# A change to a kernel

A Trainium2 kernel in Tile. Each change is traced through the code before it is run; then its result is given, and at the end why.

## The inputs

From the reference program:

~~~python
kernel_name = 'mk_decoder_preln_d1_seqx_r4_af1ab0'
~~~

The reference program's inputs, by name, type and shape:

~~~text
x: float32 [2, 512, 1024]
ctx_4096: float32 [2, 1024, 1024]
L0_attn_w_qkv: float32 [1536, 1024]
L0_attn_b_qkv: float32 [1536]
L0_attn_w_o: float32 [1024, 1024]
L0_attn_b_o: float32 [1024]
L0_xattn_x1_scale: float32 [1]
L0_xattn_x1_zp: float32 [1]
L0_xattn_x2_scale: float32 [1]
L0_xattn_x2_zp: float32 [1]
L0_ffn_W_org: float32 [1024, 1024]
L0_ffn_lora_down: float32 [8, 1024, 64]
L0_ffn_lora_up: float32 [8, 64, 1024]
L0_ffn_lora_keys: float32 [8, 128]
L0_ffn_Wq: float32 [128, 1024]
~~~

## The kernel

This version passes the check below.

~~~python
import heapq
import math
from contextlib import ExitStack
import concourse.bass as bass
import concourse.tile as tile
from concourse import mybir
from concourse.masks import make_identity
from concourse._compat import with_exitstack
F32 = mybir.dt.float32
BF16 = mybir.dt.bfloat16
AF = mybir.ActivationFunctionType
ALU = mybir.AluOpType
AX = mybir.AxisListType
P = 128
B, S, D = 2, 512, 1024
NH, NKV, HD = 32, 8, 32
CTX = 1024
E, R = 8, 64
KD = 128
NT = S // P
NK = D // P
NC = NH * HD // P
KV = NKV * HD
EPS = 1e-5
QMIN, QMAX = 0.0, 255.0
ROUND = 1.5 * 2.0**23
MASKED = -1e20
BIG = 3.0e38
HALF = 128.0
IN_ORDER = {
    getattr(mybir.EngineType, n) for n in ('PE', 'DVE', 'Activation', 'Pool')
}
RING = 12
SLOT_S = (1.3, 1.9, 2.5, 3.1)
SLOT_T = (2.2, 0.7, 0.5, 0.2)
FILL_1 = 131.0
FILL_2 = 165.0
@with_exitstack
def kernel_body(
    ctx: ExitStack,
    tc: tile.TileContext,
    x: bass.AP,
    cx: bass.AP,
    wqT: bass.AP,
    wkvT: bass.AP,
    bqk: bass.AP,
    bv: bass.AP,
    woT: bass.AP,
    bo: bass.AP,
    qp: bass.AP,
    worgT: bass.AP,
    down: bass.AP,
    up: bass.AP,
    keysT: bass.AP,
    wqfT: bass.AP,
    cos: bass.AP,
    sin: bass.AP,
    out: bass.AP,
):
    nc = tc.nc
    ctx.enter_context(tc.manual_schedule(engines=IN_ORDER))
    stack = ctx.enter_context(ExitStack())
    pool = lambda name, bufs, on=stack, **kw: on.enter_context(tc.tile_pool(name=name, bufs=bufs, **kw))
    PSUM = bass.MemoryType.PSUM
    const = pool("const", 1)
    ring = pool("ring", RING)
    act = pool("act", 3)
    xres = pool("xres", 1)
    xnp = pool("xn", 2)
    small = pool("small", 2)
    ps_mm = pool("ps_mm", 3, space=PSUM)
    attn = ExitStack()
    kvp = pool("kv", 2, attn)
    qtp = pool("qt", 8, attn)
    rope = pool("rope", 2, attn)
    ptp = pool("pt", 1, attn)
    msp = pool("ms", 3, attn)
    ps_sc = pool("ps_sc", 1, attn, space=PSUM)
    ps_pv = pool("ps_pv", 1, attn, space=PSUM)
    def constant(shape, name, dtype=F32):
        return const.tile(shape, dtype, tag=name, name=name)
    def load_x(dst, i):
        nc.sync.dma_start(dst, x[i * P : (i + 1) * P, :])
    xt = [xres.tile([P, D], F32, tag=f"x{t}", name=f"x0_{t}") for t in range(NT)]
    for t in range(NT):
        load_x(xt[t], t)
    bqk_sb = constant([P, NC + 2], "bqk_sb")
    nc.scalar.dma_start(bqk_sb, bqk)
    bv_sb = constant([P, KV], "bv_sb")
    nc.scalar.dma_start(bv_sb, bv.broadcast_to([P, KV]))
    cos_sb = constant([P, S], "cos_sb")
    nc.scalar.dma_start(cos_sb, cos)
    sin_sb = constant([P, S], "sin_sb")
    nc.scalar.dma_start(sin_sb, sin)
    qp_sb = constant([P, 4], "qp_sb")
    nc.scalar.dma_start(qp_sb, qp.broadcast_to([P, 4]))
    keys_sb = constant([P, E], "keys_sb")
    nc.scalar.dma_start(keys_sb, keysT)
    ident = constant([P, P], "ident")
    make_identity(nc, ident)
    identb = constant([P, P], "identb", BF16)
    nc.vector.tensor_copy(identb, ident)
    ones = constant([P, P], "ones")
    nc.gpsimd.memset(ones, 1.0)
    onesb = constant([P, P], "onesb", BF16)
    nc.gpsimd.memset(onesb, 1.0)
    power = constant([P, 1], "power")
    nc.gpsimd.memset(power, -0.5)
    mask = constant([P, S], "mask", BF16)
    nc.gpsimd.memset(mask, 0.0)
    nc.gpsimd.affine_select(
        out=mask[:, S - P :],
        in_=mask[:, S - P :],
        compare_op=ALU.is_ge,
        fill=MASKED,
        base=0,
        pattern=[[-1, P]],
        channel_multiplier=1,
    )
    spread = constant([P, P], "spread", BF16)
    nc.gpsimd.memset(spread, 1.0)
    for sign, base in ((1, -3), (-1, 5)):
        nc.gpsimd.affine_select(
            out=spread,
            in_=spread,
            compare_op=ALU.is_ge,
            fill=0.0,
            base=base,
            pattern=[[-32 * sign, 4], [0, 32]],
            channel_multiplier=sign,
        )
    terms = []
    for i in range(2):
        m = constant([P, NT, 4, 32], f"terms{i}", BF16)
        nc.gpsimd.memset(m, 0.0)
        terms.append(m)
    inv_s = constant([P, 2], "inv_s")
    nc.vector.reciprocal(inv_s[:, 0:1], qp_sb[:, 0:1])
    nc.vector.reciprocal(inv_s[:, 1:2], qp_sb[:, 2:3])
    z_off = constant([P, 2], "z_off")
    for w in range(2):
        nc.vector.tensor_scalar(
            z_off[:, w : w + 1], qp_sb[:, 2 * w + 1 : 2 * w + 2], -1.0, HALF, ALU.mult, ALU.add
        )
    s12 = constant([P, 1], "s12")
    nc.vector.tensor_tensor(s12, qp_sb[:, 0:1], qp_sb[:, 2:3], ALU.mult)
    zs = constant([P, 2], "zs")
    nc.vector.tensor_scalar(zs, z_off, s12, None, ALU.mult)
    zz = constant([P, 1], "zz")
    nc.vector.tensor_scalar(zz, z_off[:, 0:1], zs[:, 1:2], float(CTX), ALU.mult, ALU.mult)
    def load_tiles(src, name, cols, per, width):
        rows = src.shape[0]
        tiles = []
        for j in range(rows // P // per):
            w = ring.tile([P, per, width], F32, tag="w", name=f"{name}{j}")
            nc.sync.dma_start(
                w, src[j * per * P : (j + 1) * per * P, cols].rearrange("(c p) n -> p c n", p=P)
            )
            tiles.append(w)
        return lambda k: tiles[k // per][:, k % per, :]
    def load_rows(src, name):
        n = src.shape[1]
        return load_tiles(src, name, slice(0, n), 1024 // n, n)
    turn = [0]
    def evacuate(dst, src):
        turn[0] += 1
        if turn[0] % 2 and "x1" in done:
            nc.scalar.copy(dst, src)
        else:
            nc.vector.tensor_copy(dst, src)
    def moments(src, name):
        st = small.tile([P, 2, 6], F32, tag="bnst", name=f"st_{name}")
        for h in range(2):
            nc.vector.bn_stats(st[:, h, :], src[:, h * 512 : (h + 1) * 512])
        mv = small.tile([P, 2], F32, tag="mv", name=f"mv_{name}")
        nc.vector.bn_aggr(mv, st.rearrange("p a b -> p (a b)"))
        rstd = small.tile([P, 1], F32, tag="rstd", name=f"rstd_{name}")
        nc.vector.tensor_scalar(rstd, mv[:, 1:2], EPS, None, ALU.add)
        nc.gpsimd.tensor_tensor(rstd, rstd, power, ALU.pow)
        return mv[:, 0:1], rstd
    def normal(dst, src, mean, rstd):
        nc.vector.tensor_scalar(dst, src, mean, rstd, ALU.subtract, ALU.mult)
    def transpose_f32(dst, t, src, name):
        for g in range(NK // 4):
            ps = ps_mm.tile([P, 4, P], F32, tag="mm", name=f"tr_{name}_{g}")
            for j in range(4):
                k = 4 * g + j
                nc.tensor.transpose(ps[:, j, :], src[:, k * P : (k + 1) * P], ident)
                yield 0.11
            evacuate(dst[:, 4 * g : 4 * g + 4, t * P : (t + 1) * P], ps)
    now = [0.0]
    count = [0]
    due = []
    done = set()
    def after(us, fn):
        count[0] += 1
        heapq.heappush(due, (now[0] + us, count[0], fn))
    def tick(us):
        now[0] += us
        while due and due[0][0] <= now[0]:
            heapq.heappop(due)[2]()
    def settle():
        while due:
            heapq.heappop(due)[2]()
    queue = []
    credit = [0.0]
    at = [0]
    def step():
        key, gen = queue[0]
        try:
            us = next(gen)
            credit[0] -= us
            tick(us)
        except StopIteration:
            queue.pop(0)
            if key[0] != "q" and key[0] != "k":
                done.add(key)
    def may_start():
        key = queue[0][0]
        if key == ("post", 0):
            return at[0] > NC
        return key[0] != "q" or key[1] < at[0] + NC - 1
    def fill(us):
        credit[0] += us
        while queue and credit[0] > 0 and may_start():
            step()
    def need(key):
        while key not in done:
            if any(k == key for k, _ in queue):
                step()
            else:
                heapq.heappop(due)[2]()
    side = []
    free = [False]
    def piece(fn, key=None):
        side.append((fn, key))
        if free[0]:
            side_work(1)
    def side_work(n):
        for _ in range(n):
            if side:
                fn, key = side.pop(0)
                fn()
                if key:
                    done.add(key)
    def force(key):
        while key not in done:
            side_work(1)
    swap = [i ^ 1 for i in range(32)]
    xT, kTs, vs, qTs = {}, {}, {}, {}
    def rotate(dst, ps, bias_col, key):
        name = "_".join(map(str, key))
        raw = rope.tile([P, S], F32, tag="raw", name=f"raw_{name}")
        nc.scalar.activation(raw, ps, AF.Identity, bias=bqk_sb[:, bias_col : bias_col + 1])
        def turn_pairs():
            sh = rope.tile([P, S], F32, tag="sh", name=f"sh_{name}", bufs=1)
            nc.vector.stream_shuffle(sh, raw, swap)
            nc.gpsimd.tensor_tensor(raw, raw, cos_sb, ALU.mult)
            nc.vector.tensor_tensor(sh, sh, sin_sb, ALU.mult)
            def add():
                nc.vector.tensor_tensor(dst, raw, sh, ALU.add)
                done.add(key)
            after(2.2, add)
        after(0.9, turn_pairs)
    def g_project(dst, b, w, bias_col, key):
        ps = ps_mm.tile([P, S], F32, tag="mm", name="pj_" + "_".join(map(str, key)))
        for k in range(NK):
            nc.tensor.matmul(ps, w(k), xT[b][:, k, :], start=(k == 0), stop=(k == NK - 1))
            yield 0.86
        rotate(dst, ps, bias_col, key)
    def g_k(b):
        kTs[b] = kvp.tile([P, 2, S], F32, tag="kT", name=f"kT{b}")
        for c in range(2):
            yield from g_project(kTs[b][:, c, :], b, wk[c], NC + c, ("k", b, c))
    def g_q(b, c):
        qTs[b, c] = qtp.tile([P, S], F32, tag="qT", name=f"qT{b}_{c}")
        yield from g_project(qTs[b, c], b, wq[c], c, ("q", b * NC + c))
    def g_v(b, tiles=range(NT)):
        if b not in vs:
            vs[b] = kvp.tile([P, NT, KV], F32, tag="v", name=f"v{b}")
        for t in tiles:
            ps = ps_mm.tile([P, KV], F32, tag="mm", name=f"v_{b}_{t}")
            for k in range(NK):
                nc.tensor.matmul(
                    ps, xT[b][:, k, t * P : (t + 1) * P], wv(k), start=(k == 0), stop=(k == NK - 1)
                )
                yield 0.43
            nc.vector.tensor_tensor(vs[b][:, t, :], ps, bv_sb, ALU.add)
    wvs = load_tiles(wkvT, "wv", slice(KV, 2 * KV), 4, KV)
    wv = wvs
    wk = [load_tiles(wkvT, f"wk{c}_", slice(c * P, (c + 1) * P), NK, P) for c in range(2)]
    wq = [load_tiles(wqT, f"wq{c}_", slice(c * P, (c + 1) * P), NK, P) for c in range(NC)]
    x1_raw = act.tile([P, NT, D], F32, tag="act", name="x1_raw")
    for t in range(NT):
        load_x(x1_raw[:, t, :], NT + t)
    def load_bo(name):
        t = xnp.tile([P, D], F32, tag="xn", name=name)
        nc.scalar.dma_start(t, bo.broadcast_to([P, D]))
        return t
    def run(gen):
        for us in gen:
            tick(us)
    xT[0] = act.tile([P, NK, S], F32, tag="act", name="xT0")
    for t in range(NT):
        xn = xnp.tile([P, D], F32, tag="xn", name=f"xn_a{t}")
        normal(xn, xt[t], *moments(xt[t], f"a{t}"))
        run(transpose_f32(xT[0], t, xn, f"a{t}"))
        run(g_v(0, [t]))
    run(g_k(0))
    bo_sb = load_bo("bo0")
    for t in range(NT):
        mean, rstd = moments(x1_raw[:, t, :], f"a{NT + t}")
        nc.gpsimd.tensor_tensor(xt[t], xt[t], bo_sb, ALU.add)
        normal(x1_raw[:, t, :], x1_raw[:, t, :], mean, rstd)
        if t % 2:
            run(g_q(0, t // 2))
    def g_x1():
        xT[1] = act.tile([P, NK, S], F32, tag="act", name="xT1")
        for t in range(NT):
            yield from transpose_f32(xT[1], t, x1_raw[:, t, :], f"a{NT + t}")
    scale = 1.0 / math.sqrt(HD)
    stats, mT, pts, pvs, oT = {}, {}, {}, {}, {}
    def row(s):
        return slice(32 * s, 32 * s + 32)
    def scores(g, t):
        b, c = divmod(g, NC)
        klen = (t + 1) * P
        if g not in stats:
            stats[g] = small.tile([P, NT, 4, 2], F32, tag="stats", name=f"stats{g}")
        sc = ps_sc.tile([P, 4, S], F32, tag="sc", name=f"sc{g}_{t}")
        for s in range(4):
            nc.tensor.matmul(
                sc[:, s, :klen],
                qTs[b, c][row(s), t * P : (t + 1) * P],
                kTs[b][row(s), c // 4, :klen],
                start=True,
                stop=True,
            )
        tick(0.2 + 0.86 * klen / S)
        for s in range(4):
            ms = msp.tile([P, S], F32, tag="ms", name=f"ms{g}_{t}_{s}")
            least = stats[g][:, t, s, 0:1]
            nc.vector.tensor_tensor_reduce(
                out=ms[:, :klen],
                in0=sc[:, s, :klen],
                in1=mask[:, S - klen :],
                scale=-scale,
                scalar=BIG,
                op0=ALU.add,
                op1=ALU.min,
                accum_out=least,
            )
            nc.scalar.activation(
                ms[:, :klen],
                ms[:, :klen],
                AF.Exp,
                bias=least,
                scale=-1.0,
                accum_out=stats[g][:, t, s, 1:2],
            )
    def split(g):
        st = stats.pop(g)
        nc.vector.reciprocal(st[:, :, :, 1], st[:, :, :, 1])
        nc.gpsimd.tensor_scalar(st[:, :, :, 0], st[:, :, :, 0], 1.0 / scale, None, ALU.mult)
        term = terms[g % 2][:, :, :, 0:6].rearrange("p t s (w i) -> p t s w i", i=3)
        nc.gpsimd.tensor_copy(term[..., 0], st)
        nc.gpsimd.tensor_tensor(st, st, term[..., 0], ALU.subtract)
        nc.gpsimd.tensor_copy(term[..., 1], st)
        nc.gpsimd.tensor_tensor(term[..., 2], st, term[..., 1], ALU.subtract)
    def turn_terms(g):
        ps = ps_mm.tile([P, NT, P], BF16, tag="mm", name=f"tm{g}")
        for t in range(NT):
            nc.tensor.transpose(
                ps[:, t, :], terms[g % 2][:, t, :, :].rearrange("p a b -> p (a b)"), identb
            )
        mT[g] = small.tile([P, S], BF16, tag="mT", name=f"mT{g}")
        nc.scalar.copy(mT[g], ps.rearrange("p a b -> p (a b)"))
        tick(0.3)
    def weights(g, kb):
        b, c = divmod(g, NC)
        n = S - kb * P
        sc = ps_sc.tile([P, 4, S], F32, tag="sc", name=f"st{g}_{kb}")
        for s in range(4):
            nc.tensor.matmul(
                sc[:, s, :n],
                kTs[b][row(s), c // 4, kb * P : (kb + 1) * P],
                qTs[b, c][row(s), kb * P :],
                start=True,
                stop=False,
            )
        for s in range(4):
            nc.tensor.matmul(
                sc[:, s, :n],
                onesb[32 * s : 32 * s + 3, :],
                mT[g][32 * s : 32 * s + 3, kb * P :],
                start=False,
                stop=True,
            )
        tick(0.2 + 1.1 * n / S)
        pt = ptp.tile([P, 4, n], F32, tag=f"pt{kb}", name=f"pt{g}_{kb}")
        nc.scalar.activation(pt, sc[:, :, :n], AF.Exp, scale=scale)
        nc.gpsimd.affine_select(
            out=pt[:, :, :P],
            in_=pt[:, :, :P],
            compare_op=ALU.is_ge,
            fill=0.0,
            base=0,
            pattern=[[0, 4], [1, P]],
            channel_multiplier=-1,
        )
        pts[g, kb] = pt
    def attend(g, kb):
        b, c = divmod(g, NC)
        if kb == 0:
            pvs[g] = ps_pv.tile([P, S], F32, tag="pv", name=f"pv{g}")
        pt = pts.pop((g, kb))
        for s in range(4):
            h = 4 * (c // 4) + s
            nc.tensor.matmul(
                pvs[g][row(s), kb * P :],
                vs[b][:, kb, h * HD : (h + 1) * HD],
                pt[:, s, :],
                start=(kb == 0),
                stop=(kb == NT - 1),
            )
        tick(0.3 + 0.86 * (S - kb * P) / S)
        if kb == NT - 1:
            if c == 0:
                oT[b] = act.tile([P, NC, S], F32, tag="act", name=f"oT{b}")
            inv = ps_mm.tile([P, S], F32, tag="mm", name=f"inv{g}")
            nc.tensor.matmul(inv, spread, mT.pop(g), start=True, stop=True)
            tick(0.3)
            inv_sb = small.tile([P, S], F32, tag="inv", name=f"inv_sb{g}", bufs=1)
            nc.scalar.copy(inv_sb, inv)
            pv = pvs.pop(g)
            after(0.8, lambda: nc.vector.tensor_tensor(oT[b][:, c, :], pv, inv_sb, ALU.mult))
    q1T, x3T, q2, corr, xs, hs = {}, {}, {}, {}, {}, {}
    row_sum = {}
    def load_ctx(b, on, width, dst):
        parts = [(k, c) for k in range(CTX // P) for c in range(0, D, width)]
        raws = {}
        def load(i):
            k, c = parts[i]
            raws[i] = on[0].tile([P, width], F32, tag=on[1], name=f"ctx{b}_{k}_{c}")
            nc.sync.dma_start(raws[i], cx[b][k * P : (k + 1) * P, c : c + width])
        def scaled(i):
            r = raws[i]
            nc.scalar.activation(r, r, AF.Identity, bias=qp_sb[:, 3:4], scale=inv_s[:, 1:2])
        def rounded(i):
            k, c = parts[i]
            if c == 0:
                q2[b, k] = dst(k)
            r = raws.pop(i)
            nc.vector.tensor_scalar(r, r, QMIN, QMAX, ALU.max, ALU.min)
            nc.vector.tensor_scalar(
                q2[b, k][:, c : c + width], r, ROUND, ROUND + HALF, ALU.add, ALU.subtract
            )
        def part(i):
            if i >= 2:
                rounded(i - 2)
            if 1 <= i <= len(parts):
                scaled(i - 1)
            if i < len(parts):
                load(i)
        return [lambda i=i: part(i) for i in range(len(parts) + 2)]
    def g_columns(b):
        corr[b] = const.tile([P, D], F32, tag="corr", name=f"corr{b}")
        for h in range(2):
            cols = slice(h * 512, (h + 1) * 512)
            ps = ps_mm.tile([P, 512], F32, tag="mm", name=f"cs{b}_{h}")
            for k in range(CTX // P):
                nc.tensor.matmul(
                    ps, onesb, q2[b, k][:, cols], start=(k == 0), stop=(k == CTX // P - 1)
                )
                yield 0.22
            nc.scalar.activation(corr[b][:, cols], ps, AF.Identity, scale=zs[:, 0:1])
    def g_tokens(b, t, h, terms_, name, how):
        cols = slice(h * 512, (h + 1) * 512)
        ps = ps_mm.tile([P, 512], F32, tag="mm", name=f"{name}{b}_{t}_{h}")
        for k, (l, r) in enumerate(terms_):
            nc.tensor.matmul(
                ps, l[:, t * P : (t + 1) * P], r[:, cols], start=(k == 0), stop=(k == len(terms_) - 1)
            )
            yield 0.22 if how == "ctx" else 0.86
        xh = xs[b][t][:, cols]
        if how == "ctx":
            nc.vector.scalar_tensor_tensor(xh, ps, s12, xh, ALU.mult, ALU.add)
        else:
            nc.vector.tensor_tensor(xh, xh, ps, ALU.add)
    a1 = {}
    def quantize_rows(b, t):
        name = f"b{b}_{t}"
        xi = xs[b][t]
        got = {}
        def begin():
            got["m"] = moments(xi, name)
        def scaled():
            mean, rstd = got["m"]
            nc.vector.tensor_scalar(rstd, rstd, inv_s[:, 0:1], None, ALU.mult)
            off = small.tile([P, 1], F32, tag="off", name=f"off_{name}")
            nc.vector.scalar_tensor_tensor(off, mean, rstd, qp_sb[:, 1:2], ALU.mult, ALU.subtract)
            got["x"] = xnp.tile([P, D], F32, tag="xn", name=f"xn_{name}")
            nc.vector.tensor_scalar(got["x"], xi, rstd, off, ALU.mult, ALU.subtract)
        def rounded():
            xn = got["x"]
            nc.vector.tensor_scalar(xn, xn, QMIN, QMAX, ALU.max, ALU.min)
            a = small.tile([P, D], BF16, tag="a1", name=f"a1_{name}")
            nc.vector.tensor_scalar(a, xn, ROUND, ROUND + HALF, ALU.add, ALU.subtract)
            a1[b, t] = a
            got["t"] = small.tile([P, 1], F32, tag="total", name=f"total_{name}")
            nc.scalar.activation(xn, a, AF.Copy, accum_out=got["t"])
        def corrected():
            total = got["t"]
            nc.vector.tensor_scalar(total, total, zs[:, 1:2], zz, ALU.mult, ALU.add)
            nc.vector.scalar_tensor_tensor(xi, xi, total, corr[b], ALU.add, ALU.add)
        piece(begin)
        piece(scaled)
        piece(rounded, ("a1", b, t))
        piece(corrected, ("corrected", b, t))
    def g_turn_a(b, t):
        force(("a1", b, t))
        if b not in q1T:
            q1T[b] = act.tile([P, NK, S], BF16, tag="act", name=f"q1T{b}")
        ps = ps_mm.tile([P, NK, P], BF16, tag="mm", name=f"ta{b}_{t}")
        for k in range(NK):
            nc.tensor.transpose(ps[:, k, :], a1[b, t][:, k * P : (k + 1) * P], identb)
            yield 0.06
        evacuate(q1T[b][:, :, t * P : (t + 1) * P], ps)
    x3 = {}
    def norm_rows(b, t):
        got = {}
        def begin():
            got["m"] = moments(xs[b][t], f"c{b}_{t}")
        def end():
            x3[b, t] = xnp.tile([P, D], F32, tag="xn", name=f"xn_c{b}_{t}")
            normal(x3[b, t], xs[b][t], *got["m"])
        piece(begin)
        piece(end, ("x3", b, t))
    xsums = {}
    def g_turn_x(b, t):
        force(("x3", b, t))
        if b not in x3T:
            x3T[b] = act.tile([P, NK, S], F32, tag="act", name=f"x3T{b}")
            xsums[b] = small.tile([P, NT, NK], F32, tag="xsums", name=f"xsums{b}")
        yield from transpose_f32(x3T[b], t, x3.pop((b, t)), f"c{b}_{t}")
        nc.vector.tensor_reduce(
            xsums[b][:, t, :], x3T[b][:, :, t * P : (t + 1) * P], AX.X, ALU.add
        )
    coefs = {}
    NE = E * R // P
    kscale = 1.0 / (S * math.sqrt(KD))
    def g_route(b, wqf):
        xsum = small.tile([P, NK], F32, tag="xsum", name=f"xsum{b}")
        nc.vector.tensor_reduce(xsum, xsums[b].rearrange("p t k -> p k t"), AX.X, ALU.add)
        psq = ps_mm.tile([P, 1], F32, tag="mm", name=f"psq{b}")
        for k in range(NK):
            nc.tensor.matmul(
                psq, wqf(k), xsum[:, k : k + 1], start=(k == 0), stop=(k == NK - 1)
            )
            yield 0.25
        qcol = small.tile([P, 1], F32, tag="qcol", name=f"qcol{b}")
        nc.vector.tensor_copy(qcol, psq)
        qrep = small.tile([P, P], F32, tag="qrep", name=f"qrep{b}", bufs=1)
        nc.vector.tensor_scalar(qrep, ones, qcol, None, ALU.mult)
        coefs[b] = qrep
    def g_route2(b):
        pss = ps_mm.tile([P, E], F32, tag="mm", name=f"pss{b}")
        nc.tensor.matmul(pss, coefs[b], keys_sb, start=True, stop=True)
        yield 0.3
        rmax = small.tile([P, 1], F32, tag="rmax", name=f"rmax{b}")
        nc.vector.tensor_reduce(rmax, pss, AX.X, ALU.max)
        nc.vector.tensor_scalar(rmax, rmax, -kscale, None, ALU.mult)
        ex = small.tile([P, E], F32, tag="ex", name=f"ex{b}")
        rden = small.tile([P, 1], F32, tag="rden", name=f"rden{b}")
        nc.scalar.activation(ex, pss, AF.Exp, bias=rmax, scale=kscale, accum_out=rden)
        nc.vector.reciprocal(rden, rden)
        coef = small.tile([P, NE], F32, tag="coef", name=f"coef{b}")
        pairs = ex.rearrange("p (j e) -> p j e", e=2)
        for e in range(2):
            half = slice(e * R, (e + 1) * R)
            nc.vector.tensor_scalar(
                coef[half, :], pairs[half, :, e], rden[half, :], None, ALU.mult
            )
        coefs[b] = coef
    def g_hidden(b, j, wdown):
        if j % 2 == 0:
            hs[b, j // 2] = ring.tile([P, 2, S], F32, tag="w", name=f"hs{b}_{j // 2}")
        ps = ps_mm.tile([P, S], F32, tag="mm", name=f"h{b}_{j}")
        for k in range(NK):
            nc.tensor.matmul(
                ps,
                wdown(k)[:, j * P : (j + 1) * P],
                x3T[b][:, k, :],
                start=(k == 0),
                stop=(k == NK - 1),
            )
            yield 0.86
        nc.scalar.activation(hs[b, j // 2][:, j % 2, :], ps, AF.Copy, scale=coefs[b][:, j : j + 1])
    def g_post(b, wo, last_loads):
        i0 = b * NT
        w = {}
        def both(t, terms_, name, how=""):
            for h in range(2):
                yield from g_tokens(b, t, h, terms_, name, how)
        def W(t):
            yield from both(t, [(oT[b][:, k, :], wo(k)) for k in range(NC)], "wo")
            quantize_rows(b, t)
        def C(t):
            yield from g_turn_a(b, t)
            force(("corrected", b, t))
            yield from both(t, [(q1T[b][:, k, :], q2[b, k]) for k in range(NK)], "ct", "ctx")
            norm_rows(b, t)
        def X(t):
            yield from g_turn_x(b, t)
        def B_(t):
            yield from both(t, [(x3T[b][:, k, :], w["org"](k)) for k in range(NK)], "wb")
        yield from g_columns(b)
        yield from W(0)
        yield from W(1)
        yield from W(2)
        yield from C(0)
        yield from W(3)
        w["org"] = load_rows(worgT, f"worg{b}_")
        yield from C(1)
        yield from X(0)
        yield from C(2)
        yield from B_(0)
        yield from C(3)
        wqf = load_rows(wqfT, f"wqf{b}_")
        wdown = load_rows(down, f"down{b}_")
        yield from X(1)
        for p in last_loads:
            piece(p)
        yield from B_(1)
        yield from X(2)
        yield from B_(2)
        yield from X(3)
        yield from g_route(b, wqf)
        yield from B_(3)
        yield from g_route2(b)
        wup = load_rows(up, f"up{b}_")
        for j in range(NE):
            yield from g_hidden(b, j, wdown)
        for t in range(NT):
            yield from both(
                t, [(hs[b, j // 2][:, j % 2, :], wup(j)) for j in range(NE)], "up"
            )
            nc.sync.dma_start(out[(i0 + t) * P : (i0 + t + 1) * P, :], xs[b][t])
    def q_work(i):
        return (("q", i), g_q(i // NC, i % NC))
    queue += [q_work(2), ("x1", g_x1()), q_work(3), ("v1", g_v(1)), ("k1", g_k(1))]
    queue += [q_work(i) for i in range(4, B * NC)]
    q2_0, q2_1 = [], []
    def into_0(k):
        if k % 2 == 0:
            q2_0.append(ring.tile([P, 2, D], BF16, tag="w", name=f"q2_0_{k // 2}"))
        return q2_0[k // 2][:, k % 2, :]
    def into_1(k):
        if not q2_1:
            q2_1.append(act.tile([P, CTX // P, D], BF16, tag="act", name="q2_1"))
        return q2_1[0][:, k, :]
    ctx_0 = load_ctx(0, (xnp, "xn"), D, into_0)
    ctx_1 = load_ctx(1, (rope, "raw"), D // 2, into_1)
    last = B * NC
    first = sum(SLOT_S) + NC * (sum(SLOT_S) + sum(SLOT_T)) + SLOT_S[-1]
    second = NC * (sum(SLOT_S) + sum(SLOT_T)) - 2 * SLOT_S[-1]
    rate = FILL_1 / first
    for g in range(last + 1):
        at[0] = g
        if g == NC:
            need(("k", 1, 1))
        for j in range(NT):
            t = NT - 1 - j
            if g < last:
                if j == 0:
                    need(("q", min(g + 1, last - 1)))
                scores(g, t)
            if j == 0 and g:
                if g >= 2:
                    attend(g - 2, NT - 1)
                fill(rate * SLOT_S[t] / 2)
                turn_terms(g - 1)
                if g == NC + 1:
                    rate = FILL_2 / second
                fill(rate * SLOT_S[t] / 2)
            else:
                fill(rate * SLOT_S[t])
            if g:
                weights(g - 1, j)
                side_work(1 + (len(side) > 3))
                if j:
                    attend(g - 1, j - 1)
                fill(rate * SLOT_T[j])
        if g < last:
            split(g)
        if g == 3:
            for p in ctx_0:
                piece(p)
        if g == NC - 1:
            wo_0 = load_rows(woT, "wo0_")
            xs[0] = xt
            queue.append((("post", 0), g_post(0, wo_0, ctx_1)))
    attend(last - 1, NT - 1)
    settle()
    side_work(len(side))
    attn.close()
    free[0] = True
    tail = pool("tail", 13)
    xs[1] = []
    bo_sb = load_bo("bo1")
    for t in range(NT):
        xi = tail.tile([P, D], F32, tag="w", name=f"x1_{t}")
        load_x(xi, NT + t)
        nc.gpsimd.tensor_tensor(xi, xi, bo_sb, ALU.add)
        xs[1].append(xi)
    tiles = []
    for k in range(NC):
        w = tail.tile([P, D], F32, tag="w", name=f"wo1_{k}")
        nc.sync.dma_start(w, woT[k * P : (k + 1) * P, :])
        tiles.append(w)
    queue.append((("post", 1), g_post(1, lambda k: tiles[k], [])))
    need(("post", 1))
_OUTS = [((B * S, D), "float32")]
def _layout(i):
    import numpy as np
    f32 = np.float32
    w, bias = np.asarray(i["L0_attn_w_qkv"]), np.asarray(i["L0_attn_b_qkv"])
    heads = [4 * (4 * (c // 4) + s) + c % 4 for c in range(NC) for s in range(4)]
    perm = np.concatenate([np.arange(h * HD, (h + 1) * HD) for h in heads])
    qd = NH * HD
    inv_freq = 1.0 / np.power(f32(10000.0), np.arange(0, HD, 2, dtype=f32) / f32(HD))
    ang = np.arange(S, dtype=f32)[None, :] * inv_freq.astype(f32)[:, None]
    cos = np.tile(np.repeat(np.cos(ang), 2, axis=0), (P // HD, 1))
    sign = np.tile(np.array([-1.0, 1.0], f32), P // 2)[:, None]
    sin = np.tile(np.repeat(np.sin(ang), 2, axis=0), (P // HD, 1)) * sign
    qk_bias = np.concatenate([bias[:qd][perm], bias[qd : qd + KV]])
    given = {
        "x": np.asarray(i["x"]).reshape(B * S, D),
        "ctx": np.asarray(i["ctx_4096"]),
        "wqT": w[:qd][perm].T,
        "wkvT": w[qd:].T,
        "bqk": qk_bias.reshape(NC + 2, P).T,
        "bv": bias[qd + KV :].reshape(1, KV),
        "woT": np.asarray(i["L0_attn_w_o"]).T[perm],
        "bo": np.asarray(i["L0_attn_b_o"]).reshape(1, D),
        "qp": np.concatenate(
            [np.asarray(i[f"L0_xattn_{n}"]).reshape(1) for n in ("x1_scale", "x1_zp", "x2_scale", "x2_zp")]
        ).reshape(1, 4),
        "worgT": np.asarray(i["L0_ffn_W_org"]).T,
        "down": np.asarray(i["L0_ffn_lora_down"]).transpose(1, 0, 2).reshape(D, E * R),
        "up": np.asarray(i["L0_ffn_lora_up"]).reshape(E * R, D),
        "keysT": np.asarray(i["L0_ffn_lora_keys"]).T,
        "wqfT": np.asarray(i["L0_ffn_Wq"]).T,
        "cos": cos.astype(f32),
        "sin": sin.astype(f32),
    }
    return {f"in_{n}_dram": np.ascontiguousarray(a) for n, a in given.items()}
def kernel(**inputs):
    import numpy as _np
    import concourse.bacc as _bacc
    import concourse.tile as _tile
    from concourse import mybir as _mybir
    from concourse.bass_utils import run_bass_kernel_spmd as _run
    nc = _bacc.Bacc("TRN2", target_bir_lowering=False, num_devices=1)
    arrays = _layout(inputs)
    args = []
    for name, a in arrays.items():
        args.append(nc.dram_tensor(name, a.shape, _mybir.dt.from_np(a.dtype), kind="ExternalInput").ap())
    for i, (shape, dtype) in enumerate(_OUTS):
        dt = _mybir.dt.from_np(_np.dtype(dtype))
        args.append(nc.dram_tensor(f"out_{i}_dram", shape, dt, kind="ExternalOutput").ap())
    with _tile.TileContext(nc) as tc:
        kernel_body(tc, *args)
    r = _run(nc, [arrays], core_ids=[0])
    return r.results[0]["out_0_dram"].reshape(B, S, D)
~~~

## The check

Each version is built for the chip and then run in the instruction-level simulator with its race detector on. The run must end, and the outputs must be finite and agree with the reference within bounds. A version can fail by a data race, a semaphore race, a deadlock, NaN or inf, wrong values, a read of memory that it has not written, or a refusal by the build. The simulator fills memory that was never written with NaN and refuses most reads of bytes that still belong to an earlier tile. Tile gives a tile its slot at its first write; tiles of one tag take their slots in the order in which the code first writes them, while other ready work may be reordered; a deadlock over slots is found when the kernel is built. The race detector takes semaphore waits and drains, with what follows from them, as order. Queue order serves between TensorE's matmuls and transposes, except in the row-tile case below; on another engine it does not order a compute instruction's write after an earlier compute instruction's read, whatever the distance. It also counts as data races, when nothing orders them, two engines on one PSUM bank and 32-partition quadrant, reads included; two matmuls from different row tiles of one tiling mode into one bank and quadrant; and two Pool instructions in which different Q7 cores both read or both write the same 16 partitions, the cores being counted from each operand's start partition. A wait on an engine's compute instruction covers its earlier compute instructions. Most reads of SBUF or PSUM bytes last written under another tensor's name are refused, padding included.

## Change 1, to the kernel above

~~~diff
--- before.py
+++ after.py
@@ -1,4 +1,3 @@
-import heapq
 import math
 from contextlib import ExitStack
 import concourse.bass as bass
@@ -31,8 +30,9 @@
     getattr(mybir.EngineType, n) for n in ('PE', 'DVE', 'Activation', 'Pool')
 }
 RING = 12
-SLOT_S = (1.3, 1.9, 2.5, 3.1)
-SLOT_T = (2.2, 0.7, 0.5, 0.2)
+SLOT_S = (1.8, 2.3, 2.9, 3.4)
+SLOT_T = (2.2, 0.6, 0.4, 0.1)
+SIDE = (3.4, 2.6, 1.9, 1.7)
 FILL_1 = 131.0
 FILL_2 = 165.0
 @with_exitstack
@@ -82,20 +82,7 @@
     def load_x(dst, i):
         nc.sync.dma_start(dst, x[i * P : (i + 1) * P, :])
     xt = [xres.tile([P, D], F32, tag=f"x{t}", name=f"x0_{t}") for t in range(NT)]
-    for t in range(NT):
-        load_x(xt[t], t)
-    bqk_sb = constant([P, NC + 2], "bqk_sb")
-    nc.scalar.dma_start(bqk_sb, bqk)
-    bv_sb = constant([P, KV], "bv_sb")
-    nc.scalar.dma_start(bv_sb, bv.broadcast_to([P, KV]))
-    cos_sb = constant([P, S], "cos_sb")
-    nc.scalar.dma_start(cos_sb, cos)
-    sin_sb = constant([P, S], "sin_sb")
-    nc.scalar.dma_start(sin_sb, sin)
-    qp_sb = constant([P, 4], "qp_sb")
-    nc.scalar.dma_start(qp_sb, qp.broadcast_to([P, 4]))
-    keys_sb = constant([P, E], "keys_sb")
-    nc.scalar.dma_start(keys_sb, keysT)
+    load_x(xt[0], 0)
     ident = constant([P, P], "ident")
     make_identity(nc, ident)
     identb = constant([P, P], "identb", BF16)
@@ -134,20 +121,6 @@
         m = constant([P, NT, 4, 32], f"terms{i}", BF16)
         nc.gpsimd.memset(m, 0.0)
         terms.append(m)
-    inv_s = constant([P, 2], "inv_s")
-    nc.vector.reciprocal(inv_s[:, 0:1], qp_sb[:, 0:1])
-    nc.vector.reciprocal(inv_s[:, 1:2], qp_sb[:, 2:3])
-    z_off = constant([P, 2], "z_off")
-    for w in range(2):
-        nc.vector.tensor_scalar(
-            z_off[:, w : w + 1], qp_sb[:, 2 * w + 1 : 2 * w + 2], -1.0, HALF, ALU.mult, ALU.add
-        )
-    s12 = constant([P, 1], "s12")
-    nc.vector.tensor_tensor(s12, qp_sb[:, 0:1], qp_sb[:, 2:3], ALU.mult)
-    zs = constant([P, 2], "zs")
-    nc.vector.tensor_scalar(zs, z_off, s12, None, ALU.mult)
-    zz = constant([P, 1], "zz")
-    nc.vector.tensor_scalar(zz, z_off[:, 0:1], zs[:, 1:2], float(CTX), ALU.mult, ALU.mult)
     def load_tiles(src, name, cols, per, width):
         rows = src.shape[0]
         tiles = []
@@ -162,9 +135,10 @@
         n = src.shape[1]
         return load_tiles(src, name, slice(0, n), 1024 // n, n)
     turn = [0]
+    xn_done = []
     def evacuate(dst, src):
         turn[0] += 1
-        if turn[0] % 2 and "x1" in done:
+        if turn[0] % 2 or not xn_done:
             nc.scalar.copy(dst, src)
         else:
             nc.vector.tensor_copy(dst, src)
@@ -188,20 +162,7 @@
                 nc.tensor.transpose(ps[:, j, :], src[:, k * P : (k + 1) * P], ident)
                 yield 0.11
             evacuate(dst[:, 4 * g : 4 * g + 4, t * P : (t + 1) * P], ps)
-    now = [0.0]
-    count = [0]
-    due = []
     done = set()
-    def after(us, fn):
-        count[0] += 1
-        heapq.heappush(due, (now[0] + us, count[0], fn))
-    def tick(us):
-        now[0] += us
-        while due and due[0][0] <= now[0]:
-            heapq.heappop(due)[2]()
-    def settle():
-        while due:
-            heapq.heappop(due)[2]()
     queue = []
     credit = [0.0]
     at = [0]
@@ -210,7 +171,6 @@
         try:
             us = next(gen)
             credit[0] -= us
-            tick(us)
         except StopIteration:
             queue.pop(0)
             if key[0] != "q" and key[0] != "k":
@@ -229,39 +189,42 @@
             if any(k == key for k, _ in queue):
                 step()
             else:
-                heapq.heappop(due)[2]()
-    side = []
+                side_piece()
+    soon, side = [], []
+    spare = [0.0]
     free = [False]
-    def piece(fn, key=None):
-        side.append((fn, key))
+    def piece(us, fn, key=None, where=side):
+        where.append((us, fn, key))
         if free[0]:
-            side_work(1)
-    def side_work(n):
-        for _ in range(n):
-            if side:
-                fn, key = side.pop(0)
-                fn()
-                if key:
-                    done.add(key)
+            side_work(100.0)
+    def side_piece():
+        us, fn, key = (soon or side).pop(0)
+        fn()
+        spare[0] -= us
+        if key:
+            done.add(key)
+    def side_work(us):
+        spare[0] = min(spare[0], 1.0) + us
+        while (soon or side) and spare[0] > 0:
+            side_piece()
     def force(key):
         while key not in done:
-            side_work(1)
+            side_piece()
     swap = [i ^ 1 for i in range(32)]
     xT, kTs, vs, qTs = {}, {}, {}, {}
     def rotate(dst, ps, bias_col, key):
         name = "_".join(map(str, key))
-        raw = rope.tile([P, S], F32, tag="raw", name=f"raw_{name}")
-        nc.scalar.activation(raw, ps, AF.Identity, bias=bqk_sb[:, bias_col : bias_col + 1])
-        def turn_pairs():
+        bias = bqk_sb[:, bias_col : bias_col + 1]
+        bias_swapped = bsw_sb[:, bias_col : bias_col + 1]
+        def first():
             sh = rope.tile([P, S], F32, tag="sh", name=f"sh_{name}", bufs=1)
-            nc.vector.stream_shuffle(sh, raw, swap)
-            nc.gpsimd.tensor_tensor(raw, raw, cos_sb, ALU.mult)
-            nc.vector.tensor_tensor(sh, sh, sin_sb, ALU.mult)
-            def add():
-                nc.vector.tensor_tensor(dst, raw, sh, ALU.add)
-                done.add(key)
-            after(2.2, add)
-        after(0.9, turn_pairs)
+            nc.vector.stream_shuffle(sh, ps, swap)
+            nc.vector.scalar_tensor_tensor(sh, sh, bias_swapped, sin_sb, ALU.add, ALU.mult)
+            def second():
+                nc.vector.scalar_tensor_tensor(dst, ps, bias, cos_sb, ALU.add, ALU.mult)
+                nc.vector.tensor_tensor(dst, dst, sh, ALU.add)
+            soon.insert(0, (1.5, second, key))
+        piece(1.5, first, None, soon)
     def g_project(dst, b, w, bias_col, key):
         ps = ps_mm.tile([P, S], F32, tag="mm", name="pj_" + "_".join(map(str, key)))
         for k in range(NK):
@@ -286,40 +249,84 @@
                 )
                 yield 0.43
             nc.vector.tensor_tensor(vs[b][:, t, :], ps, bv_sb, ALU.add)
-    wvs = load_tiles(wkvT, "wv", slice(KV, 2 * KV), 4, KV)
-    wv = wvs
+    wv = load_tiles(wkvT, "wv", slice(KV, 2 * KV), 4, KV)
+    for t in range(1, NT):
+        load_x(xt[t], t)
+    bv_sb = constant([P, KV], "bv_sb")
+    nc.sync.dma_start(bv_sb, bv.broadcast_to([P, KV]))
     wk = [load_tiles(wkvT, f"wk{c}_", slice(c * P, (c + 1) * P), NK, P) for c in range(2)]
-    wq = [load_tiles(wqT, f"wq{c}_", slice(c * P, (c + 1) * P), NK, P) for c in range(NC)]
+    bqk_sb = constant([P, NC + 2], "bqk_sb")
+    nc.sync.dma_start(bqk_sb, bqk)
+    cos_sb = constant([P, S], "cos_sb")
+    nc.sync.dma_start(cos_sb, cos)
+    sin_sb = constant([P, S], "sin_sb")
+    nc.sync.dma_start(sin_sb, sin)
+    wq = [load_tiles(wqT, f"wq{c}_", slice(c * P, (c + 1) * P), NK, P) for c in range(2)]
     x1_raw = act.tile([P, NT, D], F32, tag="act", name="x1_raw")
     for t in range(NT):
         load_x(x1_raw[:, t, :], NT + t)
+    wq += [load_tiles(wqT, f"wq{c}_", slice(c * P, (c + 1) * P), NK, P) for c in range(2, NC)]
+    qp_sb = constant([P, 4], "qp_sb")
+    nc.sync.dma_start(qp_sb, qp.broadcast_to([P, 4]))
+    keys_sb = constant([P, E], "keys_sb")
+    nc.sync.dma_start(keys_sb, keysT)
     def load_bo(name):
         t = xnp.tile([P, D], F32, tag="xn", name=name)
         nc.scalar.dma_start(t, bo.broadcast_to([P, D]))
         return t
     def run(gen):
-        for us in gen:
-            tick(us)
+        for _ in gen:
+            pass
     xT[0] = act.tile([P, NK, S], F32, tag="act", name="xT0")
+    xn0 = []
+    def norm_x0(t):
+        xn0.append(xnp.tile([P, D], F32, tag="xn", name=f"xn_a{t}"))
+        normal(xn0[t], xt[t], *moments(xt[t], f"a{t}"))
+    norm_x0(0)
+    norm_x0(1)
     for t in range(NT):
-        xn = xnp.tile([P, D], F32, tag="xn", name=f"xn_a{t}")
-        normal(xn, xt[t], *moments(xt[t], f"a{t}"))
-        run(transpose_f32(xT[0], t, xn, f"a{t}"))
+        run(transpose_f32(xT[0], t, xn0[t], f"a{t}"))
+        if t + 2 < NT:
+            norm_x0(t + 2)
         run(g_v(0, [t]))
-    run(g_k(0))
+    xn_done.append(True)
+    bsw_sb = constant([P, NC + 2], "bsw_sb")
+    nc.vector.stream_shuffle(bsw_sb, bqk_sb, swap)
     bo_sb = load_bo("bo0")
-    for t in range(NT):
+    def norm_x1(t):
         mean, rstd = moments(x1_raw[:, t, :], f"a{NT + t}")
-        nc.gpsimd.tensor_tensor(xt[t], xt[t], bo_sb, ALU.add)
         normal(x1_raw[:, t, :], x1_raw[:, t, :], mean, rstd)
-        if t % 2:
-            run(g_q(0, t // 2))
+    for c in range(2):
+        kTs[0] = kTs[0] if c else kvp.tile([P, 2, S], F32, tag="kT", name="kT0")
+        run(g_project(kTs[0][:, c, :], 0, wk[c], NC + c, ("k", 0, c)))
+        side_work(10.0)
+        norm_x1(c)
+        nc.gpsimd.tensor_tensor(xt[c], xt[c], bo_sb, ALU.add)
+    for c in range(2):
+        run(g_q(0, c))
+        side_work(10.0)
+        norm_x1(2 + c)
+        nc.gpsimd.tensor_tensor(xt[2 + c], xt[2 + c], bo_sb, ALU.add)
+    inv_s = constant([P, 2], "inv_s")
+    nc.vector.reciprocal(inv_s[:, 0:1], qp_sb[:, 0:1])
+    nc.vector.reciprocal(inv_s[:, 1:2], qp_sb[:, 2:3])
+    z_off = constant([P, 2], "z_off")
+    for w in range(2):
+        nc.vector.tensor_scalar(
+            z_off[:, w : w + 1], qp_sb[:, 2 * w + 1 : 2 * w + 2], -1.0, HALF, ALU.mult, ALU.add
+        )
+    s12 = constant([P, 1], "s12")
+    nc.vector.tensor_tensor(s12, qp_sb[:, 0:1], qp_sb[:, 2:3], ALU.mult)
+    zs = constant([P, 2], "zs")
+    nc.vector.tensor_scalar(zs, z_off, s12, None, ALU.mult)
+    zz = constant([P, 1], "zz")
+    nc.vector.tensor_scalar(zz, z_off[:, 0:1], zs[:, 1:2], float(CTX), ALU.mult, ALU.mult)
     def g_x1():
         xT[1] = act.tile([P, NK, S], F32, tag="act", name="xT1")
         for t in range(NT):
             yield from transpose_f32(xT[1], t, x1_raw[:, t, :], f"a{NT + t}")
     scale = 1.0 / math.sqrt(HD)
-    stats, mT, pts, pvs, oT = {}, {}, {}, {}, {}
+    stats, mT, invs, pts, pvs, oT = {}, {}, {}, {}, {}, {}
     def row(s):
         return slice(32 * s, 32 * s + 32)
     def scores(g, t):
@@ -336,7 +343,6 @@
                 start=True,
                 stop=True,
             )
-        tick(0.2 + 0.86 * klen / S)
         for s in range(4):
             ms = msp.tile([P, S], F32, tag="ms", name=f"ms{g}_{t}_{s}")
             least = stats[g][:, t, s, 0:1]
@@ -375,7 +381,13 @@
             )
         mT[g] = small.tile([P, S], BF16, tag="mT", name=f"mT{g}")
         nc.scalar.copy(mT[g], ps.rearrange("p a b -> p (a b)"))
-        tick(0.3)
+    def spread_sums(g):
+        invs[g] = ps_mm.tile([P, S], F32, tag="mm", name=f"inv{g}")
+        nc.tensor.matmul(invs[g], spread, mT[g], start=True, stop=True)
+    def keep_sums(g):
+        inv_sb = small.tile([P, S], F32, tag="inv", name=f"inv_sb{g}", bufs=1)
+        nc.scalar.copy(inv_sb, invs[g])
+        invs[g] = inv_sb
     def weights(g, kb):
         b, c = divmod(g, NC)
         n = S - kb * P
@@ -396,7 +408,6 @@
                 start=False,
                 stop=True,
             )
-        tick(0.2 + 1.1 * n / S)
         pt = ptp.tile([P, 4, n], F32, tag=f"pt{kb}", name=f"pt{g}_{kb}")
         nc.scalar.activation(pt, sc[:, :, :n], AF.Exp, scale=scale)
         nc.gpsimd.affine_select(
@@ -423,17 +434,10 @@
                 start=(kb == 0),
                 stop=(kb == NT - 1),
             )
-        tick(0.3 + 0.86 * (S - kb * P) / S)
         if kb == NT - 1:
             if c == 0:
                 oT[b] = act.tile([P, NC, S], F32, tag="act", name=f"oT{b}")
-            inv = ps_mm.tile([P, S], F32, tag="mm", name=f"inv{g}")
-            nc.tensor.matmul(inv, spread, mT.pop(g), start=True, stop=True)
-            tick(0.3)
-            inv_sb = small.tile([P, S], F32, tag="inv", name=f"inv_sb{g}", bufs=1)
-            nc.scalar.copy(inv_sb, inv)
-            pv = pvs.pop(g)
-            after(0.8, lambda: nc.vector.tensor_tensor(oT[b][:, c, :], pv, inv_sb, ALU.mult))
+            nc.vector.tensor_tensor(oT[b][:, c, :], pvs.pop(g), invs.pop(g), ALU.mult)
     q1T, x3T, q2, corr, xs, hs = {}, {}, {}, {}, {}, {}
     row_sum = {}
     def load_ctx(b, on, width, dst):
@@ -455,14 +459,16 @@
             nc.vector.tensor_scalar(
                 q2[b, k][:, c : c + width], r, ROUND, ROUND + HALF, ALU.add, ALU.subtract
             )
-        def part(i):
-            if i >= 2:
-                rounded(i - 2)
-            if 1 <= i <= len(parts):
-                scaled(i - 1)
-            if i < len(parts):
-                load(i)
-        return [lambda i=i: part(i) for i in range(len(parts) + 2)]
+        n = len(parts)
+        load(0)
+        load(1)
+        for i in range(n):
+            piece(0.8, lambda i=i: scaled(i))
+            def turn_over(i=i):
+                rounded(i)
+                if i + 2 < n:
+                    load(i + 2)
+            piece(1.4 * width / D + 0.2, turn_over)
     def g_columns(b):
         corr[b] = const.tile([P, D], F32, tag="corr", name=f"corr{b}")
         for h in range(2):
@@ -513,10 +519,10 @@
             total = got["t"]
             nc.vector.tensor_scalar(total, total, zs[:, 1:2], zz, ALU.mult, ALU.add)
             nc.vector.scalar_tensor_tensor(xi, xi, total, corr[b], ALU.add, ALU.add)
-        piece(begin)
-        piece(scaled)
-        piece(rounded, ("a1", b, t))
-        piece(corrected, ("corrected", b, t))
+        piece(1.9, begin)
+        piece(1.5, scaled)
+        piece(1.5, rounded, ("a1", b, t))
+        piece(1.6, corrected, ("corrected", b, t))
     def g_turn_a(b, t):
         force(("a1", b, t))
         if b not in q1T:
@@ -534,8 +540,8 @@
         def end():
             x3[b, t] = xnp.tile([P, D], F32, tag="xn", name=f"xn_c{b}_{t}")
             normal(x3[b, t], xs[b][t], *got["m"])
-        piece(begin)
-        piece(end, ("x3", b, t))
+        piece(1.9, begin)
+        piece(1.0, end, ("x3", b, t))
     xsums = {}
     def g_turn_x(b, t):
         force(("x3", b, t))
@@ -560,7 +566,7 @@
             yield 0.25
         qcol = small.tile([P, 1], F32, tag="qcol", name=f"qcol{b}")
         nc.vector.tensor_copy(qcol, psq)
-        qrep = small.tile([P, P], F32, tag="qrep", name=f"qrep{b}", bufs=1)
+        qrep = small.tile([P, P], F32, tag="a1", name=f"qrep{b}")
         nc.vector.tensor_scalar(qrep, ones, qcol, None, ALU.mult)
         coefs[b] = qrep
     def g_route2(b):
@@ -596,55 +602,63 @@
             )
             yield 0.86
         nc.scalar.activation(hs[b, j // 2][:, j % 2, :], ps, AF.Copy, scale=coefs[b][:, j : j + 1])
-    def g_post(b, wo, last_loads):
+    def g_post(b, wo, more):
         i0 = b * NT
         w = {}
-        def both(t, terms_, name, how=""):
+        def half(t, h, terms_, name, how=""):
+            yield from g_tokens(b, t, h, terms_, name, how)
+        def W(t, h):
+            yield from half(t, h, [(oT[b][:, k, :], wo(k)) for k in range(NC)], "wo")
+            if h and t < NT - 1:
+                quantize_rows(b, t)
+        def A(t):
+            yield from g_turn_a(b, t)
+        def C(t):
+            force(("corrected", b, t))
             for h in range(2):
-                yield from g_tokens(b, t, h, terms_, name, how)
-        def W(t):
-            yield from both(t, [(oT[b][:, k, :], wo(k)) for k in range(NC)], "wo")
-            quantize_rows(b, t)
-        def C(t):
-            yield from g_turn_a(b, t)
-            force(("corrected", b, t))
-            yield from both(t, [(q1T[b][:, k, :], q2[b, k]) for k in range(NK)], "ct", "ctx")
+                yield from half(t, h, [(q1T[b][:, k, :], q2[b, k]) for k in range(NK)], "ct", "ctx")
             norm_rows(b, t)
         def X(t):
             yield from g_turn_x(b, t)
-        def B_(t):
-            yield from both(t, [(x3T[b][:, k, :], w["org"](k)) for k in range(NK)], "wb")
+        def B_(t, h):
+            yield from half(t, h, [(x3T[b][:, k, :], w["org"](k)) for k in range(NK)], "wb")
         yield from g_columns(b)
-        yield from W(0)
-        yield from W(1)
-        yield from W(2)
-        yield from C(0)
-        yield from W(3)
-        w["org"] = load_rows(worgT, f"worg{b}_")
-        yield from C(1)
-        yield from X(0)
-        yield from C(2)
-        yield from B_(0)
-        yield from C(3)
+        yield from W(0, 0)
+        yield from W(0, 1)
+        for t in range(1, NT):
+            yield from W(t, 0)
+            yield from A(t - 1)
+            yield from W(t, 1)
+            if t == NT - 1:
+                w["org"] = load_rows(worgT, f"worg{b}_")
+                yield from X(0)
+                quantize_rows(b, t)
+            yield from C(t - 1)
+        yield from B_(0, 0)
+        yield from A(NT - 1)
+        yield from X(1)
+        yield from B_(0, 1)
+        yield from C(NT - 1)
         wqf = load_rows(wqfT, f"wqf{b}_")
         wdown = load_rows(down, f"down{b}_")
-        yield from X(1)
-        for p in last_loads:
-            piece(p)
-        yield from B_(1)
+        if more:
+            more()
+        yield from B_(1, 0)
         yield from X(2)
-        yield from B_(2)
+        yield from B_(1, 1)
+        yield from B_(2, 0)
+        yield from B_(2, 1)
         yield from X(3)
+        yield from B_(3, 0)
         yield from g_route(b, wqf)
-        yield from B_(3)
+        yield from B_(3, 1)
         yield from g_route2(b)
         wup = load_rows(up, f"up{b}_")
         for j in range(NE):
             yield from g_hidden(b, j, wdown)
         for t in range(NT):
-            yield from both(
-                t, [(hs[b, j // 2][:, j % 2, :], wup(j)) for j in range(NE)], "up"
-            )
+            for h in range(2):
+                yield from half(t, h, [(hs[b, j // 2][:, j % 2, :], wup(j)) for j in range(NE)], "up")
             nc.sync.dma_start(out[(i0 + t) * P : (i0 + t + 1) * P, :], xs[b][t])
     def q_work(i):
         return (("q", i), g_q(i // NC, i % NC))
@@ -659,8 +673,6 @@
         if not q2_1:
             q2_1.append(act.tile([P, CTX // P, D], BF16, tag="act", name="q2_1"))
         return q2_1[0][:, k, :]
-    ctx_0 = load_ctx(0, (xnp, "xn"), D, into_0)
-    ctx_1 = load_ctx(1, (rope, "raw"), D // 2, into_1)
     last = B * NC
     first = sum(SLOT_S) + NC * (sum(SLOT_S) + sum(SLOT_T)) + SLOT_S[-1]
     second = NC * (sum(SLOT_S) + sum(SLOT_T)) - 2 * SLOT_S[-1]
@@ -683,26 +695,29 @@
                 if g == NC + 1:
                     rate = FILL_2 / second
                 fill(rate * SLOT_S[t] / 2)
+                spread_sums(g - 1)
             else:
                 fill(rate * SLOT_S[t])
             if g:
                 weights(g - 1, j)
-                side_work(1 + (len(side) > 3))
+                if not j:
+                    keep_sums(g - 1)
+            side_work(SIDE[j])
+            if g:
                 if j:
                     attend(g - 1, j - 1)
                 fill(rate * SLOT_T[j])
         if g < last:
             split(g)
         if g == 3:
-            for p in ctx_0:
-                piece(p)
+            load_ctx(0, (xnp, "xn"), D, into_0)
         if g == NC - 1:
             wo_0 = load_rows(woT, "wo0_")
             xs[0] = xt
-            queue.append((("post", 0), g_post(0, wo_0, ctx_1)))
+            queue.append((("post", 0), g_post(0, wo_0, lambda: load_ctx(1, (rope, "raw"), D // 2, into_1))))
     attend(last - 1, NT - 1)
-    settle()
-    side_work(len(side))
+    while soon or side:
+        side_piece()
     attn.close()
     free[0] = True
     tail = pool("tail", 13)
@@ -718,7 +733,7 @@
         w = tail.tile([P, D], F32, tag="w", name=f"wo1_{k}")
         nc.sync.dma_start(w, woT[k * P : (k + 1) * P, :])
         tiles.append(w)
-    queue.append((("post", 1), g_post(1, lambda k: tiles[k], [])))
+    queue.append((("post", 1), g_post(1, lambda k: tiles[k], None)))
     need(("post", 1))
 _OUTS = [((B * S, D), "float32")]
 def _layout(i):
~~~

### Trace

1. The diff in order.
   - The heap timer (`after`, `tick`, `settle`) goes; slot constants change and `SIDE` is added.
   - Constant DMAs move from the ACT queue to SP, and qp-derived constants move after the prologue.
   - `evacuate` uses ACT alone until `xn_done`.
   - Side work becomes costed `soon`/`side` lists.
   - `rotate` reads its `mm` bank directly through `bsw_sb`, with no `raw` tile.
   - The prologue is reordered.
   - `spread_sums`/`keep_sums` move ahead of the last `attend`.
   - `load_ctx` prefetches two pieces and pushes its own work.
   - `qrep` shares tag `a1`.
   - `g_post` interleaves W, A, C, X and B differently.

2. New operands. `stream_shuffle(sh, ps, swap)` takes fp32 PSUM into SBUF on VectorE. `scalar_tensor_tensor(dst, ps, bias, cos_sb, ...)` has one PSUM tensor and a `[P,1]` pointer scalar, and the Trainium skill (PSUM) allows VectorE one PSUM tensor input. Every start partition is 0. The result is (swap(ps)+swap(bias))·sin + (ps+bias)·cos, which is the old value. The skill states no ban on a PSUM source for the shuffle.

3. First writers. `bqk_sb` is loaded before `stream_shuffle(bsw_sb, bqk_sb, swap)`, and the first `rotate` comes after that line. `qp_sb`, `zs`, `zz` and `inv_s` are written before the main loop. `bv_sb` is loaded before `g_v`. The first 12 ring tiles (wv 2, wk 2, wq 8) fill the 12 slots without waiting, so the later constant DMAs on SP are not held.

4. Prologue `xn`, 2 slots: `xn0[0]` and `xn0[1]` are written, and transposes of t precede `norm_x0(t + 2)`. `bo0` is the fifth tile and follows all of them. Each `side_work(10.0)` runs both rope pieces (3.0), so no bank lingers there.

5. Can `mm` (3 banks) run out, since a rope now holds its bank until `second`? Rate = 131/123.4 = 1.0616; a projection costs 6.88.
   - At g=3, inside `need(("q",4))`, k1's second bank and q4's bank are pending together, which is two.
   - At g=5, 6, 7 and 8 one projection finishes at j=0. That is one pending bank, one partial, then `tm` (copied out at once) and then `inv`: three.
   - At g=9 banked credit finishes q15 and starts `g_columns`: again q15, the partial and `inv`.
   - Four would need an older rope pending across j=3 to j=0. Running `spare` by hand for g=4..8, seconds deferred at j=2 run at j=3, so none crosses.

6. Ring order. `q2_0_3` gets its slot at `rounded(6)`; if that came after `wo_0` (loaded at the end of g=7), it would wait for wq7, read by q15, with DVE in order: a cycle. Is it early enough?
   - Spare entering g=4 is 2.7. `need(q5)` spends 3.0, leaving -0.3.
   - g=4: s0 r0 s1 at j0; r1 s2 r2 at j1; q6's halves at j2 and j3; spare -0.9.
   - g=5: q7 at j0; s3 r3 at j1; q8 at j2; s4 at j3; spare -0.5.
   - g=6: q9 at j0; r4 s5 r5 at j1; q10 at j2 and j3; spare -0.9.
   - g=7: q11 at j0; q12 at j1 (its end at 106.72 lies under 107.33 credited); at j2 spare 1.0 gives s6, then 0.2 lets r6 run.
   `q2_0_3` is written at g=7, j=2, ahead of `wo_0`. The margin is small but the counts are static Python, so the order is fixed.
   The four q2_0 tiles take wv and wk slots: k1 ended within `need` at g=3, before the first `rounded`.

7. `g_columns(0)` indexes `q2[0,7]`, set in `rounded(7)`. At g=8: q13 at j0, q14 at j1, r7 at j2. `may_start` holds post 0 until g=9, so the key exists.

8. Tag `act`, 3 slots: x1_raw, xT0, xT1, then `oT0` at g=2 (g_x1 ended in g=0, 10.4 under 11.04). `oT1` comes at g=10 and `q1T0` near it; xT0 is free after q7 and xT1 after q15. `x3T0` needs oT0's slot: `X(0)` stands after `W(3,1)`, its last reader. `q2_1` follows `more()`, which stands after `C(3)`, the last reader of `q1T0`. Post 1 repeats this with x3T0, oT1 and q2_1.

9. Does the interleave overfill `xn`? FIFO for post 0: quantize 0, 1, norm 0, quantize 2, norm 1, then `X(0)` releases x3_0 before `quantize_rows(b, 3)` is pushed. Quantize 3 thus sees only x3_1 held. Norm 3 is pushed after `X(1)`, leaving x3_2 and x3_3. With `free[0]` true the pieces run at once: quantize 2 comes before norm 1, quantize 3 after `X(0)`, norm 3 after `X(1)`. Two slots suffice in both modes.

10. Row data. `W(t,1)` precedes quantize t; `force(("corrected", b, t))` precedes the ctx adds; each `X(t)` forces the normalized copy before `B_(t, 0)` alters `xs`. Row 0's B starts after `X(0)`, row 1's after `X(1)`. `xsums` is complete before `g_route`, placed after `X(3)`.

11. `inv_sb` has one buffer: `keep_sums(g)` writes it at iteration g+1; `attend(g, NT-1)` reads it at g+2, j=0, before `keep_sums(g+1)`. At g=16 `attend(14,3)` reads before `keep_sums(15)`, and the final `attend` follows. `mT[g]` stays within two buffers.

12. `a1` and `qrep`: qrep is fp32 [P,128], 512 bytes in a 2 KiB slot, written after all four `A(t)` reads; the next batch's `a1` follows `g_route2`.

13. Later ring: worg's 8 tiles take the slots of `wo_0` after `W(3,1)`. wqf and wdown0-2 take q2_0's after `C(3)`. wdown3 waits for wqf, last read in `g_route`, and is first read in `g_hidden`. SP is not among the in-order engines, so the ctx_1 loads need not stand behind it.

14. Does ctx_1 finish before `attn.close()`? `more()` comes about 100 into post 0, and the second phase supplies about 165, so it is called inside the loop. `while soon or side: side_piece()` empties the rest. The `raw` tag holds two tiles, with `load(i + 2)` after `rounded(i)`. `tail` is 52 KiB against about 64 KiB released.

15. Forecast: a pass is expected. The riskiest access is `q2_0_3`'s first write against `wo_0`, closed by the g=7, j=2 count; next is the rope's hold on `mm`, closed by the three-bank count. The remaining doubt is a slip in those hand counts, which would show as a build-time deadlock.

Verdict before the run: it passes the check (chance of passing: 80 in 100).

### Result

The version passed the check.

## Why change 1 passed

A near version deadlocked:

~~~text
DeadlockException: Deadlock detected!
Tile ctx1_1_0_3231 (needed by I-3232, InstDMACopy from kernel.py::449) is waiting for a slot of tag 'raw' of pool 'rope' (bufs=2); all of that tag's slots are held by ctx1_0_0_3138, ctx1_0_512_3140.
Tile x3T0_2727 (needed by I-2734, InstTensorCopy from kernel.py::144) is waiting for a slot of tag 'act' of pool 'act' (bufs=3); all of that tag's slots are held by oT0_768, oT1_2334, q1T0_2347.
Tile sc11_0_2763 (needed by I-2764, InstMatmult from kernel.py::339) is waiting for a slot of tag 'sc' of pool 'ps_sc' (bufs=1); all of that tag's slots are held by st10_2_2744.
[cut]
~~~

From that version to this one:

~~~diff
--- before.py
+++ after.py
@@ -610,5 +610,5 @@
         def W(t, h):
             yield from half(t, h, [(oT[b][:, k, :], wo(k)) for k in range(NC)], "wo")
-            if h:
+            if h and t < NT - 1:
                 quantize_rows(b, t)
         def A(t):
@@ -629,9 +629,9 @@
             yield from W(t, 0)
             yield from A(t - 1)
-            if t == NT - 1:
-                yield from X(0)
             yield from W(t, 1)
             if t == NT - 1:
                 w["org"] = load_rows(worgT, f"worg{b}_")
+                yield from X(0)
+                quantize_rows(b, t)
             yield from C(t - 1)
         yield from B_(0, 0)
~~~

The easiest break is the `act` tag, with three slots. In batch 0 `oT0`, `oT1` and `q1T0` fill it when `X(0)` makes the first write of `x3T0`. A slot comes free only when `oT0`'s last reader, `W(3,1)`, is done: its matmuls read `oT[b][:, k, :]`. The passing code writes `yield from W(t, 1)` before `yield from X(0)`.

The near version has `X(0)` before `W(t, 1)`. Its message shows that: `x3T0` waits, needed by an InstTensorCopy (`evacuate`), and the holders are `oT0`, `oT1` and `q1T0`. PE, DVE and ACT are scheduled in code order, and `W(3,1)` comes later in the code than that copy. PE stops at `sc11_0` with matmuls of `W(3,1)` still behind it: the 28 numbers between I-2734 and `sc11_0_2763` cannot hold the rest of `X(0)`, `weights(10, 2)`, `attend(10, 1)` and all of `W(3,1)`. The slot that `sc11_0` needs is held by `st10_2`, which an `Exp` on ACT reads. The message is cut and does not say what holds that `Exp`; the likely link is the other half of `X(0)`'s evacuation, which `evacuate` alternates onto ACT and which writes `x3T0` too. The `raw` wait is a likely consequence, since DVE pieces later in the code than the copy free its slots.

The same edit holds back `quantize_rows(b, 3)`. With `X(0)` now later, quantizing in `W(3,1)` could put a third tile on the two-slot `xn` tag ahead of `x3_0`'s readers; in batch 1, where `piece` runs at once, `x3_0` and `x3_1` would both be held (not run). `if h and t < NT - 1:` and the call after `X(0)` prevent it.

That a slot is given at the first write is stated in the check, and the message shows the slots still held; that a tile keeps its slot until its last accessor is done is how Tile releases tiles.

On a chip. No chip run of this version is shown, and a pass in the simulator leaves that open.

The trace in hindsight. The forecast was right. Step 8 decided it: `oT0`'s slot and `X(0)` after `W(3,1)`, the very order that the near version broke; step 9 closed the `xn` side. Step 15 instead ranked `q2_0_3` as riskiest. Its recount agrees: q12 costs up to 106.72 against 107.33 credited, and `r6` runs at g=7, j=2.

Step 14 is false in "about 100 into post 0": the pieces before `more()` sum to 3.52 + 55.04 + 1.92 + 14.08 + 1.76 + 13.76 = 90.08, earlier still, so its conclusion stands. The pass settles the doubts about a slip in the bank and ring counts for this build.

To carry over. When work on one in-order schedule is interleaved anew, check for each new tile's first write on an in-order engine that the last accessor of the slot it needs is already emitted, in every tag that the moved call touches.
